# A change to a kernel

A Trainium2 kernel in raw Bass. Each change is traced through the code before it is run; then its result is given, and at the end why.

## The inputs

From the reference program:

~~~python
kernel_name = 'mk_early_fusion_d1_tok_img768_r4_7f7ecd'
~~~

The reference program's inputs, by name, type and shape:

~~~text
x: float32 [16, 3, 224, 224]
txt: float32 [16, 512, 192]
L0_tok_W: float32 [192, 768]
L0_tok_b: float32 [192]
L0_attn_W_in: float32 [192, 902]
L0_attn_conv_w: float32 [512, 4]
L0_attn_conv_b: float32 [512]
L0_attn_dt_bias: float32 [6]
L0_attn_A_log: float32 [6]
L0_attn_D: float32 [6]
L0_attn_norm_w: float32 [384]
L0_attn_W_out: float32 [384, 192]
L0_ffn_Ws: float32 [192, 9]
L0_ffn_bs: float32 [9]
L0_ffn_W1: float32 [9, 192, 768]
L0_ffn_b1: float32 [9, 768]
L0_ffn_W2: float32 [9, 768, 192]
L0_ffn_b2: float32 [9, 192]
~~~

## The kernel

This version passes the check below. Parts that the changes do not touch are left out, as marked.

~~~python
import numpy as np
from contextlib import ExitStack
import concourse.bass as bass
from concourse import mybir
TIMES = 16
N_PATCH = 196
N_TEXT = 512
POSITIONS = N_PATCH + N_TEXT
D = 192
DK0 = 128
DK1 = D - DK0
P = 128
POS_TILE = P // TIMES
GT = 3
GROUPS = -(-POSITIONS // (POS_TILE * GT))
TILES = GROUPS * GT
TOKENS = POSITIONS * TIMES
ROWS = TILES * P
D_INNER = 384
HEADS = 6
HEADDIM = 64
D_STATE = 64
PIX = 768
EXPERTS = 9
D_FF = 768
FCH = D_FF // P
# ... lines 27 to 33 stand in the diff
class Group:
    def __init__(self, j, r, cycle=2):
        self.j, self.r, self.cycle = j, r, cycle
        self.par = r % 2
    @property
    def n(self):
        return self.j * self.cycle + self.r
    def shift(self, d):
        q = self.r + d
        return Group(self.j + q // self.cycle, q % self.cycle, self.cycle)
def at_least(eng, sem, value):
    if isinstance(value, int) and value <= 0:
        return
    eng.wait_ge(sem, value)
def settle(eng, always):
    eng.sem_inc(always, 1)
class Chain:
    def __init__(self, eng, sem, n, per):
        self.eng, self.sem, self.n, self.per, self.k = eng, sem, n, per, 0
    def step(self, ins):
        self.k += 1
        ins.then_inc(self.sem, 1)
    def sync(self):
        at_least(self.eng, self.sem, self.n * self.per + self.k)
    def link(self, ins):
        self.step(ins)
        self.sync()
    def done(self):
        assert self.k == self.per, (self.k, self.per)
def build_kernel(nc, x, txt, tok_W, tok_b, W_in, conv_w, conv_b, dt_bias, A_log, D_skip, norm_w, W_out,
                 Ws, bs, W1, b1, W2, b2, out):
    f32, bf16, f16, i32 = mybir.dt.float32, mybir.dt.bfloat16, mybir.dt.float16, mybir.dt.int32
    ALU, ACT, AX = mybir.AluOpType, mybir.ActivationFunctionType, mybir.AxisListType
    h_rows = nc.dram_tensor("h_rows", (ROWS, D), f32).ap()
# ... lines 68 to 71 left out
    with ctx:
        def sb(name, shape, dt=f32):
            return ctx.enter_context(nc.sbuf_tensor(name, shape, dt))
        def sem(name):
            return ctx.enter_context(nc.semaphore(name))
# ... lines 77 to 83 left out
        ones = sb("ones", [P, P])
# ... lines 85 to 92 left out
        magnitude, magnitude_all, bits, scale, inverse = [sb(n, [P, 4]) for n in
                                                          ("magnitude", "magnitude_all", "bits", "scale", "inverse")]
        inv_h, inv_out, g_scale, neg_inv_out, inv_logit, inv_in, inv_in2 = [
            sb(n, [P, 1]) for n in ("inv_h", "inv_out", "g_scale", "neg_inv_out", "inv_logit", "inv_in", "inv_in2")]
        sizes, sizes2 = sb("sizes", [P, EXPERTS + 1]), sb("sizes2", [P, EXPERTS + 1])
        g_scale_row = sb("g_scale_row", [2, P], f16)
# ... lines 99 to 116 left out
        b1_in, b1_hi, b1_lo = sb("b1_in", [P, B1C]), sb("b1_hi", [P, B1C], f16), sb("b1_lo", [P, B1C], f16)
        B2P = EXPERTS * D // B2R
        b2_in, b2_hi, b2_lo = sb("b2_in", [B2P, B2R]), sb("b2_hi", [B2P, B2R], f16), sb("b2_lo", [B2P, B2R], f16)
        HALF = 8 * 224
        RB = 2 * 3 * 14
        ET = N_PATCH // 2
# ... lines 123 to 140 left out
        XT = [[arena[:, STAGE + (2 * r + u) * XTW:STAGE + (2 * r + u + 1) * XTW] for u in range(2)] for r in range(2)]
        patch_WT = arena[:, STAGE + 4 * XTW:STAGE + 4 * XTW + 6 * D].rearrange("p (c i d) -> p c i d", c=3, i=2)
        class Area:
            def __init__(self, at=0):
                self.at = at
            def take(self, size, parts=P):
                a = arena[0:parts, self.at:self.at + size]
                self.at += size
                assert self.at <= ARENA, self.at
# ... lines 150 to 165 stand in the diff
        n32 = k3(ar.take(GT * D), D)
        nAC = ar.take(GT * P).bitcast(f16).rearrange("p (a k t) -> p a k t", a=2, k=GT)
        nD = ar.take(GT * P // 2).bitcast(f16).rearrange("p (k t) -> p k t", k=GT)
        nE = ar.take(GT * P // 2).bitcast(f16).rearrange("p (k t) -> p k t", k=GT)
        decay_in = ar.take(GT * HEADS * TIMES)
        decay = ar.take(GT * HEADS * TIMES)
# ... lines 172 to 198 left out
        HOT = 10
        iota_q = rt.take(P // 2).bitcast(bf16)
        iota_i16 = rt.take((SLOT_TILES + 1) // 2).bitcast(bf16)[:, 0:SLOT_TILES]
        iota_i = rt.take(SLOT_TILES)
        row_p1 = rt.take(1)
        seg0, count, before, total_e, tiles_e, tile_end, slot0 = [rt.take(EXPERTS) for _ in range(7)]
# ... lines 205 to 207 left out
        at_i = rt.take(TILES * SLOT_TILES).bitcast(bf16).rearrange("p (k t i) -> p k t i", t=2, i=SLOT_TILES)
        SL = SLOT_TILES
        sums, = [rt.take(2 * SL)]
        row_f, empty, time_f, past = rt.take(SL), rt.take(SL), rt.take(SL), rt.take(SL * EXPERTS).rearrange("p (i e) -> p i e", e=EXPERTS)
# ... lines 212 to 230 left out
        ps = ctx.enter_context(nc.psum_tensor("ps", [P, 8, 512], f32))
# ... lines 232 to 236 left out
        ld_b = sem("ld_b")
        mx_v = sem("mx_v")
        mx_done = sem("mx_done")
        sc_v = sem("sc_v")
        sc_g = sem("sc_g")
        cv_hi = sem("cv_hi")
        cv_lo = sem("cv_lo")
        bias_v = sem("bias_v")
        ld_pix = sems("ld_pix", 2)
        txt_copied = sem("txt_copied")
        pad_zeroed = sem("pad_zeroed")
# ... lines 248 to 255 left out
        pix_ev_a = sem("pix_ev_a")
        pix_ev_v = sem("pix_ev_v")
        emb_mm = sem("emb_mm")
        emb_v = sem("emb_v")
        st_emb = sems("st_emb", 2)
# ... lines 261 to 303 left out
        sm_c = sem("sm_c")
        row_done = sem("row_done")
        st_rows = sems("st_rows", 2)
# ... lines 307 to 313 stand in the diff
        rt_done = sem("rt_done")
        f_ids = sem("f_ids")
        f_oids = sem("f_oids")
# ... lines 317 to 325 left out
        mix_c = sem("mix_c")
        mix_done = sem("mix_done")
        block = ctx.enter_context(nc.Block())
# ... lines 329 to 335 stand in the diff
        MX_FIRST, MX_V = 8, 13
        SC_ROUTER, SC_ALL = 18, 29
        DT_LINKS = 9 + LOG1P_TERMS - 1
        RT_COUNT, RT_SLOT = 16, 35
        SM_LINKS = 8
        WP_BANKS = ((0, 5), (5, 5), (10, 4))
        T2_BANK = (2, 3, 4)
        Y_BANK = (7, 6, 7)
        O_BANK, O_COL = (1, 1, 0), (0, D, 0)
        def pix_move(group, u, q, w0, nw_):
            src = ps[:, 1 + 3 * u + q, 0:nw_ * RB].rearrange("p (w r) -> p w r", r=RB)
            dst = XT[group.par][u].rearrange("p (r w) -> p w r", w=14)[:, w0:w0 + nw_]
            return dst, src
        def valid(group, total=GROUPS):
            n = group.n
            return not isinstance(n, int) or 0 <= n < total
        LOOP0, LOOP1 = 6, 28
        SLOT_LOOP0, SLOT_LOOP1 = 4, 92
        def pipeline(eng, step, first=-1, loop0=LOOP0, loop1=LOOP1, last=GROUPS + 3, cycle=2):
            for n in range(first, loop0):
                step(Group(n // cycle, n % cycle, cycle))
            with eng.Fori(loop0 // cycle, loop1 // cycle) as j:
                for r in range(cycle):
# ... lines 359 to 365 stand in the diff
                between()
# ... lines 367 to 375 stand in the diff
            pipeline(eng, step, -2, SLOT_LOOP0, SLOT_LOOP1, SLOT_TILES + 1, 4)
        def slot_valid(group):
            return valid(group, SLOT_TILES)
        def form_M(eng, k):
            g = G_m[:, k, :].rearrange("p (n j) -> p n j", j=TIMES).unsqueeze(1).to_broadcast([P, HEADS, POS_TILE, TIMES])
            d = decay.rearrange("p (k h j) -> p k h j", k=GT, h=HEADS)[:, k].unsqueeze(2).to_broadcast([P, HEADS, POS_TILE, TIMES])
            return eng.tensor_tensor(M_all[:, k].rearrange("p h (n j) -> p h n j", j=TIMES), g, d, ALU.mult)
        @block.sync
        def _(sp):
            sp.dma_start(patch_W, tok_W.rearrange("(a p) k -> p a k", a=2)).then_inc(ld_pw, 16)
            sp.dma_start(pix[0], x_blocks[0:RB, 0:HALF]).then_inc(ld_pix[0], 16)
            sp.dma_start(pix[1], x_blocks[0:RB, HALF:2 * HALF]).then_inc(ld_pix[1], 16)
            def load_pix(group):
                for u in range(2):
# ... lines 390 to 393 left out
                    sp.dma_start(pix[u], x_blocks[bass.ds(row0, RB), u * HALF:(u + 1) * HALF]).then_inc(ld_pix[u], 16)
            def load_stage(e):
                one = lambda ap: ap[bass.ds(e, 1)].rearrange("a p f -> p (a f)") if len(ap.shape) == 3 else ap[bass.ds(e, 1)]
                sp.dma_start(stage[:, 0:D_FF], one(W1[:, 0:DK0, :])).then_inc(ld_stage, 16)
                for i in range(2):
                    sp.dma_start(stage[i * DK1:(i + 1) * DK1, D_FF:2 * D_FF], one(W1[:, DK0:D, :])).then_inc(ld_stage, 16)
                sp.dma_start(stage[:, 2 * D_FF:STAGE].rearrange("p (a c d) -> p a c d", a=1, d=D),
                             W2.rearrange("e (c p) d -> p e c d", p=P)[:, bass.ds(e, 1)]).then_inc(ld_stage, 16)
            load_stage(0)
            load_pix(Group(0, 1))
            def patch_step(s):
# ... lines 405 to 407 left out
                if valid(prv, 8):
                    for b in range(2):
                        entry = prv.n * 2 + b
                        if not isinstance(entry, int):
                            entry = sp.snap(entry)
                        at_least(sp, emb_v, 2 * prv.n + b + 1)
                        sp.dma_start(emb_rows[:, bass.ds(entry, 1)], hp[b].unsqueeze(1)).then_inc(st_emb[b], 16)
                e = s.shift(1).n
                if not isinstance(e, int):
# ... lines 417 to 427 stand in the diff
                    row0 = sp.snap(row0)
                return dst, row0, s
            def load_h(group):
                dst, row0, s = load_rows(h_in[group.par], group, ld_h)
                at_least(sp, x32_done, group.n - 1)
                sp.dma_start(dst, h_rows[bass.ds(row0, GT * P), :].rearrange("(k p) d -> p k d", p=P)).then_inc(ld_h[group.par], 16)
            def load_res(group):
                dst, row0, s = load_rows(rows[group.par][:, :, D:2 * D], group, ld_res)
                at_least(sp, st_rows[group.par], 16 * group.j)
                sp.dma_start(dst, h_rows[bass.ds(row0, GT * P), :].rearrange("(k p) d -> p k d", p=P)).then_inc(ld_res[group.par], 16)
            def store_rows(group):
# ... lines 439 to 442 left out
                sp.dma_start(ffn_rows[bass.ds(row0, GT * P), :].rearrange("(k p) d -> p k d", p=P), rows[group.par]).then_inc(st_rows[group.par], 16)
            def step(group):
                if valid(group.shift(2)):
                    load_h(group.shift(2))
                if valid(group.shift(-3)):
                    store_rows(group.shift(-3))
                if valid(group.shift(-1)):
                    load_res(group.shift(-1))
                e = split_of(group)
                if e is not None:
                    if e + 1 < EXPERTS:
                        sp.wait_ge(cv_hi, e + 1)
                        sp.wait_ge(cv_lo, e + 1)
                        load_stage(e + 1)
                if e == 1:
                    sp.wait_ge(bias_v, 4)
                    for r, (one, two) in enumerate(((b1_hi, b2_hi), (b1_lo, b2_lo))):
                        sp.dma_start(b1_rows[r].rearrange("(p c) -> p c", c=B1C), one[:, :]).then_inc(st_b, 16)
                        sp.dma_start(b2_rows[r].rearrange("(p c) -> p c", c=B2R), two[:, :]).then_inc(st_b, 16)
# ... lines 462 to 468 stand in the diff
        @block.gpsimd
        def _(pool):
            pool.memset(zeros, 0.0).then_inc(prep_g, 1)
# ... lines 472 to 480 left out
            pool.dma_start(h_rows[TOKENS:ROWS, :].rearrange("(p a) d -> p (a d)", p=96),
                           zeros[0:96, :]).then_inc(pad_zeroed, 16)
# ... lines 483 to 489 left out
            pool.affine_select(out=later[:, :], in_=later[:, :], compare_op=ALU.is_ge, fill=0.0, base=TIMES - 1,
                               pattern=up_blocks, channel_multiplier=-1).then_inc(prep_g, 1)
            pool.affine_select(out=causal[:, :], in_=causal[:, :], compare_op=ALU.is_ge, fill=0.0, base=0,
# ... lines 493 to 506 stand in the diff
                settle(pool, settled_g)
                neg, shift, mean = {id(rs1): (neg1, shift1, mv1), id(rs2): (neg2, shift2, mv2), id(rsy): (None, None, None)}[id(dst)]
                tmp = {id(rs1): var1, id(rs2): var2, id(rsy): ms}[id(dst)]
                ch.link(pool.tensor_scalar(tmp, src, scale / times ** 2, EPS / times ** 2, ALU.mult, ALU.add))
# ... lines 511 to 520 left out
            def step(group):
                nxt, prv, pp = group.shift(1), group.shift(-1), group.shift(-2)
                if valid(prv):
                    at_least(pool, dec_done, prv.n + 1)
                    at_least(pool, Gm_done, prv.n + 1)
                    at_least(pool, y_mm, 3 * prv.n)
                    form_M(pool, 1).then_inc(M_g, 1)
                if valid(nxt):
                    at_least(pool, x32_done, nxt.n)
                if valid(nxt):
                    power(mv1.rearrange("p (k s) -> p s k", s=2)[:, 1, :], rs1, ln1_p, nxt, 1.0, ln1_c, 6 * (nxt.n + 1), X_SCALE)
                if valid(prv):
                    form_M(pool, 2).then_inc(M_g, 1)
                if valid(nxt):
                    at_least(pool, xhi_done, nxt.n + 1)
                    lo_parts(xn_h, xn32).then_inc(xlo_done, 1)
                if valid(pp):
                    at_least(pool, n32_done, pp.n)
                if valid(pp):
                    power(mv2.rearrange("p (k s) -> p s k", s=2)[:, 1, :], rs2, ln2_p, pp, 1.0, ln2_c, 6 * (pp.n + 1), X_SCALE)
                if valid(pp):
                    at_least(pool, nhi_done, pp.n + 1)
                    lo_parts(rows_h[pp.par], n32).then_inc(nlo_done, 1)
                if valid(prv):
                    power(ssq, rsy, rsy_c, prv, 1.0 / D_INNER, sq_done, 3 * (prv.n + 1))
                if valid(group):
                    at_least(pool, silu_done, 4 * group.n + 3)
                    at_least(pool, y1_done, 3 * group.n)
                    for k in range(GT):
                        ins = pool.tensor_tensor(
                            xD[:, k, :].rearrange("p (h e) -> p h e", h=HEADS),
# ... lines 552 to 557 stand in the diff
            pool.iota(iota_q, [[1, P]], base=0, channel_multiplier=0, allow_small_or_imprecise_dtypes=True).then_inc(rt_g, 1)
            pool.iota(iota_i, [[1, SL]], base=0, channel_multiplier=0, allow_small_or_imprecise_dtypes=True).then_inc(rt_g, 1)
            pool.iota(iota_i16, [[1, SL]], base=0, channel_multiplier=0, allow_small_or_imprecise_dtypes=True).then_inc(rt_g, 1)
            pool.iota(row_p1, [[1, 1]], base=1, channel_multiplier=1, allow_small_or_imprecise_dtypes=True).then_inc(rt_g, 1)
            pool.memset(earlier_rows[:, :], 1.0).then_inc(rt_g, 1)
# ... lines 563 to 568 stand in the diff
                settle(pool, settled_g)
                pool.tensor_copy(ids_in[:, t.r:t.r + 1], row_ids[:, bass.ds(t.n, 1)]).then_inc(f_ids, 1)
                pool.wait_ge(f_ids, t.n + 1)
                settle(pool, settled_g)
                pool.indirect_dma_start(tok_row[t.r], None, ffn_rows,
                                        bass.IndirectOffsetOnAxis(ap=ids_in[:, t.r:t.r + 1], axis=0),
                                        bounds_check=ROWS - 1, oob_is_err=False).then_inc(f_rows[t.r], 16)
            def scatter(t):
                at_least(pool, f_out[t.r], 16 * t.j)
                settle(pool, settled_g)
                pool.tensor_copy(ids_out[:, t.r:t.r + 1], out_ids[:, bass.ds(t.n, 1)]).then_inc(f_oids, 1)
# ... lines 580 to 582 left out
                pool.indirect_dma_start(out_rows, bass.IndirectOffsetOnAxis(ap=ids_out[:, t.r:t.r + 1], axis=0),
                                        mixed[t.par], None,
                                        bounds_check=TOKENS - 1, oob_is_err=False).then_inc(f_out[t.r], 16)
# ... lines 586 to 592 left out
        def _(act):
            act.dma_start(tok_b_bc[:, :], tok_b.rearrange("(a d) -> a d", a=1).to_broadcast([P, D])).then_inc(ld_tb, 16)
            act.dma_start(conv_bc, conv_w.rearrange("(a c) k -> a (c k)", a=1).to_broadcast([P, 2048])).then_inc(ld_w, 16)
# ... lines 596 to 603 left out
            act.dma_start(small_in[:, 0:6], A_log.rearrange("(a c) -> a c", a=1).to_broadcast([P, 6])).then_inc(ld_w, 16)
            act.dma_start(D_bc[:, :], D_skip.rearrange("(a c) -> a c", a=1).to_broadcast([P, 6])).then_inc(ld_w, 16)
# ... lines 606 to 610 left out
            act.dma_start(nw, norm_w.rearrange("(c p) -> p c", p=P), allow_slow_non_contiguous=True).then_inc(ld_w, 16)
            act.dma_start(b1_in[:, :], b1.rearrange("e f -> (e f)").rearrange("(p c) -> p c", c=B1C)).then_inc(ld_b, 16)
            act.dma_start(b2_in[:, :], b2.rearrange("e f -> (e f)").rearrange("(p c) -> p c", c=B2R)).then_inc(ld_b, 16)
# ... lines 614 to 619 stand in the diff
                    act.dma_start(WsE[DK1 + r:DK1 + r + 1, :], bs_h[:, r * EXPERTS:(r + 1) * EXPERTS]).then_inc(ld_w, 16)
            def patch_step(s):
                if valid(s, 8):
# ... lines 623 to 630 stand in the diff
                def tanh(q):
                    if not valid(group):
                        return
# ... lines 634 to 639 left out
                    if q < 3:
                        act.activation(zs[par][:, q, :], ps[:, b, 0:384], ACT.Tanh, scale=inv_in[:, 0:1])
                        act.activation(xs[par][:, q, :], ps[:, b + 1, 0:384], ACT.Tanh, scale=inv_in[:, 0:1]).then_inc(th_done, 1)
                    else:
                        act.activation(Bs[par], ps[0:D_STATE, b, 0:384], ACT.Tanh, scale=inv_in[0:D_STATE, 0:1])
                        act.activation(Cs[par], ps[0:D_STATE, b + 1, 0:384], ACT.Tanh, scale=inv_in[0:D_STATE, 0:1]).then_inc(th_done, 1)
# ... lines 646 to 660 left out
                def move_split(AC, DD, E, sem_):
                    act.activation(AC, ps[:, 0, 0:384].bitcast(f16).rearrange("p (a k t) -> p a k t", a=2, k=GT), ACT.Copy).then_inc(sem_, 1)
                    src = ps[:, 1, 0:192].bitcast(f16).rearrange("p (k t) -> p k t", k=GT)
# ... lines 664 to 677 left out
                if valid(nxt):
# ... lines 679 to 681 left out
                    for k in range(GT):
                        last = act.activation(xn32[:, k, :], h_in[nxt.par][:, k, :], ACT.Identity, scale=rs1[:, k:k + 1], bias=shift1[:, k:k + 1])
# ... lines 684 to 700 left out
                if valid(pp):
                    at_least(act, ln2_p, 4 * (pp.n + 1))
                    at_least(act, nlo_done, pp.n)
                    for k in range(GT):
                        last = act.activation(n32[:, k, :], rows[pp.par][:, k, D:2 * D], ACT.Identity, scale=rs2[:, k:k + 1], bias=shift2[:, k:k + 1])
# ... lines 706 to 720 left out
            with act.Fori(0, TILES // HOT) as j:
                k0 = act.snap(j * HOT)
                ks = bass.ds(k0, HOT)
                act.wait_ge(hot_k, j + 1)
                act.activation(at_i[:, ks, 1, :], at_i[:, ks, 1, :], ACT.Identity, scale=row_p1).then_inc(hot_p, 1)
            act.wait_ge(rt_slots, 1)
            act.activation(sums, ps[:, 0, 0:2 * SL], ACT.Copy).then_inc(rt_a, 1)
            def slot_step(t):
                if slot_valid(t):
                    at_least(act, hid_mm, t.n + 1)
                    for i, bank in enumerate((3, 1)):
                        at_least(act, lo_done[i], t.n)
                        act.activation(g32[i].rearrange("p (b f) -> p b f", b=2), ps[:, bank:bank + 2, 0:384], ACT.Gelu, scale=inv_h[:, 0:1]).then_inc(gelu_done[i], 1)
                        at_least(act, gelu_done[i], t.n + 1)
                        at_least(act, two_mm, t.n - 1)
                        act.activation(g_hi[i][t.par], g32[i], ACT.Identity, scale=g_scale[:, 0:1]).then_inc(hi_done[i], 1)
            slot_pipeline(act, slot_step)
        @block.vector
        def _(dve):
            def cut(group):
                for u in range(2):
                    at_least(dve, ld_pix[u], 16 * (group.n + 1))
                    at_least(dve, pix_T, 2 * group.n + u - 1)
                    dve.tensor_copy(pix_by_patch[u].rearrange("p (w i j) -> p w i j", i=8, j=16),
                                    pix[u].rearrange("p (i w j) -> p w i j", i=8, j=16)).then_inc(pix_cut, 1)
                    if not isinstance(group.n, int) or group.n > 0:
                        move_pixels(group.shift(-1), u)
# ... lines 748 to 756 stand in the diff
            for n, bank in enumerate((0, 7, 4)):
                dve.tensor_copy(patch_WT[:, n], ps[:, bank, 0:2 * D].rearrange("p (i d) -> p i d", i=2)).then_inc(prep_v, 1)
            ch.k = 3
            def set_scales(cols, links):
                c = Chain(dve, sc_v, 0, 0)
                c.k = links
                c.link(dve.tensor_scalar(magnitude_all[:, cols], magnitude_all[:, cols], 2.0 ** -20, 2.0 ** 60, ALU.max, ALU.min))
                c.link(dve.tensor_scalar(bits[:, cols].bitcast(i32), magnitude_all[:, cols].bitcast(i32), 0x7f800000, None, ALU.bitwise_and))
                c.step(dve.tensor_scalar(scale[:, cols].bitcast(i32), bits[:, cols].bitcast(i32), -1.0, float(268 << 23), ALU.mult, ALU.add))
                c.link(dve.tensor_scalar(inverse[:, cols], bits[:, cols], 2.0 ** -14, None, ALU.mult))
                return c
            def between():
# ... lines 769 to 785 left out
                mx = Chain(dve, mx_v, 0, 0)
# ... lines 787 to 789 left out
                mx.step(largest(sizes[:, 0:1], Wa))
                mx.step(largest(sizes[:, 1:2], Wb))
                mx.step(dve.memset(sizes[:, 2:4], 0.0))
                mx.sync()
                mx.step(largest(sizes[0:1, 2:3], in_bias))
                mx.link(largest(sizes[0:1, 3:4], bs_in[:, :]))
# ... lines 796 to 801 stand in the diff
                sc.step(dve.tensor_scalar(inv_logit[:, :], inverse[:, 0:1], 1.0 / X_SCALE, None, ALU.mult))
                sc.link(dve.tensor_scalar(inv_in[:, :], inverse[:, 1:2], 1.0 / X_SCALE, None, ALU.mult))
                sc.link(dve.tensor_tensor(inv_in2[:, :], inv_in[:, :], inv_in[:, :], ALU.mult))
                sc.step(dve.tensor_scalar(causal_s[:, :], causal[:, :], inv_in2[:, :], None, ALU.mult))
                for src_a, src_b, bias, bias_hl, by, (A, B, DD, E) in (
# ... lines 807 to 813 left out
                    dve.scalar_tensor_tensor(bias_hl[1], bias, by[0:1], bias_hl[0], ALU.mult, ALU.subtract).then_inc(bias_v, 1)
                assert sc.k == SC_ROUTER, sc.k
            def patch_step(s):
# ... lines 817 to 822 left out
                if valid(prv, 8):
                    if not valid(prv.shift(-1)):
                        dve.wait_ge(ld_tb, 16)
                    for b in range(2):
                        at_least(dve, emb_mm, 2 * prv.n + b + 1)
                        at_least(dve, st_emb[b], 16 * prv.n)
                        dve.tensor_tensor(hp[b], ps[0:ET, 7 * b, 0:2 * D].rearrange("p (f d) -> p f d", f=2),
                                          tok_b_bc[0:ET, :].unsqueeze(1).to_broadcast([ET, 2, D]), ALU.add).then_inc(emb_v, 1)
# ... lines 831 to 863 stand in the diff
                e3 = lambda t: t.rearrange("p (k e) -> p k e", k=GT)
                bc = lambda t: t.unsqueeze(2).to_broadcast([P, GT, EXPERTS])
                cd = Chain(dve, dt_c, group.n, DT_LINKS)
                def silu(q):
# ... lines 868 to 871 left out
                    if q < 3:
# ... lines 873 to 877 left out
                        dve.scalar_tensor_tensor(xs[par][:, q, :], xs[par][:, q, :], 1.0, ps[:, b + 1, 0:384], ALU.add, ALU.mult).then_inc(silu_done, 1)
                    else:
                        dve.scalar_tensor_tensor(Bs[par], Bs[par], 1.0, ps[0:D_STATE, b, 0:384], ALU.add, ALU.mult)
                        dve.scalar_tensor_tensor(Cs[par], Cs[par], 1.0, ps[0:D_STATE, b + 1, 0:384], ALU.add, ALU.mult).then_inc(silu_done, 1)
# ... lines 882 to 990 left out
                if sm_on:
                    cs.sync()
                    cs.done()
                    dve.scalar_tensor_tensor(rows[p3.par][:, :, 2 * D:ROW_W].rearrange("p k a -> p (k a)"), r_now, 0.5, pmax,
                                             ALU.is_gt, ALU.mult).then_inc(row_done, 1)
                if dt_on:
# ... lines 997 to 1007 left out
                    dve.tensor_tensor(decay_in.rearrange("p (s j) -> p s j", j=TIMES),
                                      a_.unsqueeze(2).to_broadcast([P, SH, TIMES]),
                                      causal16[:, :].unsqueeze(1).to_broadcast([P, SH, TIMES]), ALU.mult).then_inc(dec_in_done, 1)
                if valid(group):
                    at_least(dve, G_mm, group.n + 1)
                    at_least(dve, M_v, group.n)
# ... lines 1014 to 1019 stand in the diff
                    s1, s2 = scale[:, 2:3], scale[:, 3:4]
                    dve.scalar_tensor_tensor(W1B[:, e, :], stage[:, 0:D_FF], s1, W1A[:, e, :], ALU.mult, ALU.subtract)
                    dve.scalar_tensor_tensor(W1E[0:DK1, e, :], stage[0:DK1, D_FF:2 * D_FF], s1[0:DK1], W1D[0:DK1, e, :], ALU.mult, ALU.subtract)
                    dve.scalar_tensor_tensor(W2lo[:, e].rearrange("p c d -> p (c d)"), stage[:, 2 * D_FF:STAGE], s2,
                                             W2hi[:, e].rearrange("p c d -> p (c d)"), ALU.mult, ALU.subtract).then_inc(cv_lo, 1)
# ... lines 1025 to 1065 left out
            with dve.Fori(0, TILES // HOT) as j:
                k0 = dve.snap(j * HOT)
                ks = bass.ds(k0, HOT)
                dve.tensor_tensor(at_i[:, ks, 1, :], iota_i16.unsqueeze(1).to_broadcast([P, HOT, SL]),
# ... lines 1070 to 1077 stand in the diff
            rc.link(dve.tensor_scalar(expert_f, expert_f, float(EXPERTS - 1), None, ALU.min))
            rc.link(dve.tensor_copy(expert_ids, expert_f))
            dve.wait_ge(rt_a, 1)
            rc.link(dve.tensor_scalar(empty, sums[:, SL:2 * SL], 0.5, float(ROWS), ALU.is_lt, ALU.mult))
            rc.link(dve.scalar_tensor_tensor(row_f, sums[:, 0:SL], float(P), sums[:, SL:2 * SL], ALU.mult, ALU.add))
            rc.link(dve.scalar_tensor_tensor(row_f, row_f, -1.0, empty, ALU.add, ALU.add))
            rc.link(dve.tensor_copy(row_ids, row_f))
            rc.link(dve.tensor_scalar(row_tmp, row_ids, TIMES - 1, None, ALU.bitwise_and))
# ... lines 1086 to 1091 stand in the diff
            for b in range(2):
                last = dve.memset(fE[b][DK1:E_ROWS, :], X_SCALE)
            last.then_inc(rt_done, 1)
# ... lines 1095 to 1123 left out
        def _(pe):
# ... lines 1125 to 1127 left out
            for c, bank in enumerate((0, 7, 4)):
                for i in range(2):
                    for a in range(2):
                        last = nc.tensor.transpose(ps[:, bank, i * D + a * 96:i * D + (a + 1) * 96], pw[:, a, i, :, c], ident[0:96, 0:96])
            last.then_inc(prep_pe, 1)
            def patch_step(s):
                prv = s.shift(-1)
                if valid(s, 8):
                    for u in range(2):
# ... lines 1137 to 1141 left out
                        for q, (w0, nw_) in enumerate(WP_BANKS):
                            for w in range(nw_):
                                last = nc.tensor.transpose(ps[:, 1 + 3 * u + q, w * RB:(w + 1) * RB], pix_by_patch[u][:, (w0 + w) * P:(w0 + w + 1) * P], ident[0:RB, 0:RB])
                        last.then_inc(pix_T, 1)
                if valid(prv, 8):
                    at_least(pe, pix_ev_a, 2 * (prv.n + 1))
                    at_least(pe, pix_ev_v, 2 * (prv.n + 1))
                    for b in range(2):
                        at_least(pe, emb_v, 2 * (prv.n - 1) + b + 1)
                        for f in range(2):
                            for m in range(6):
                                c, u = m // 2, m % 2
                                col = (b * 3 + c) * N_PATCH + f * ET
                                last = nc.tensor.matmul(ps[0:ET, 7 * b, f * D:(f + 1) * D], XT[prv.par][u][:, col:col + ET], patch_WT[:, c, u, :],
# ... lines 1156 to 1161 left out
            def step(group):
                nxt, prv, pp, p3 = group.shift(1), group.shift(-1), group.shift(-2), group.shift(-3)
                par = group.par
                def split_T(src, sem_):
                    AC, DD = ps[:, 0, :].bitcast(f16), ps[:, 1, :].bitcast(f16)
                    for k in range(GT):
                        nc.tensor.transpose(AC[:, k * P:(k + 1) * P], src[:, k, 0:DK0], ident_h[:, :])
                        nc.tensor.transpose(AC[:, (GT + k) * P:(GT + k + 1) * P], src[:, k, D + DK1:PK], ident_h[:, :])
                        last = nc.tensor.transpose(DD[:, k * P:(k + 1) * P], src[:, k, DK0:D + DK1], ident_h[:, :])
                    last.then_inc(sem_, 1)
                def proj(group, q):
# ... lines 1173 to 1181 left out
                    for m, (T, W, n) in enumerate(((xAC[:, 0], WiA, P), (xAC[:, 0], WiB, P), (xAC[:, 1], WiA, P), (xDD, WiD, P), (xE, WiE, E_ROWS))):
                        if q < 3:
                            for i, (c0, c1) in enumerate(((0, 384), (384, PROJ))):
                                last = nc.tensor.matmul(ps[:, b + i, 0:c1 - c0], T[0:n, q], W[0:n, c0:c1], start=m == 0, stop=m == 4)
                        else:
                            for i in range(2):
                                c0 = PROJ + i * D_STATE
                                last = nc.tensor.matmul(ps[0:D_STATE, b + i, 0:384], W[0:n, c0:c0 + D_STATE], T[0:n].rearrange("p k t -> p (k t)"),
                                                        start=m == 0, stop=m == 4)
                    last.then_inc(proj_mm, 1)
                def y_tile(k):
# ... lines 1193 to 1204 left out
                    for h in range(HEADS):
                        last = nc.tensor.matmul(ps[:, Y_BANK[k], h * HEADDIM:(h + 1) * HEADDIM], M_all[:, k, h, :],
# ... lines 1207 to 1216 left out
                if valid(p3):
                    at_least(pe, t3_ev, 3 * (p3.n + 1))
                    for k in range(GT):
                        o = ps[:, 0, 384 + k * EXPERTS:384 + (k + 1) * EXPERTS]
                        for m, (T, W) in enumerate(((nAC[:, 0, k], WsA[:, :]), (nAC[:, 0, k], WsB[:, :]), (nAC[:, 1, k], WsA[:, :]),
                                                    (nD[:, k], WsD[:, :]), (nE[0:E_ROWS, k], WsE[0:E_ROWS, :]))):
                            last = nc.tensor.matmul(o, T, W, start=m == 0, stop=m == 4)
                    last.then_inc(lg_mm, 1)
                if valid(pp):
                    for k in range(GT):
                        at_least(pe, t2_ev, 3 * pp.n + k + 1)
                        for c in range(3):
                            last = nc.tensor.matmul(ps[:, O_BANK[k], O_COL[k]:O_COL[k] + D], yT[:, k, c * P:(c + 1) * P], Wo[:, c, :],
# ... lines 1230 to 1246 left out
                if valid(prv):
                    at_least(pe, t2_ev, 3 * prv.n)
                    for k in range(GT):
# ... lines 1250 to 1253 left out
                        for c in range(3):
                            last = nc.tensor.transpose(ps[:, T2_BANK[k], c * P:(c + 1) * P], y[:, k, c * P:(c + 1) * P], ident[:, :])
# ... lines 1256 to 1258 left out
                if valid(group):
                    at_least(pe, silu_done, 4 * (group.n + 1))
                    for k in range(GT):
                        last = nc.tensor.matmul(ps[:, 7, k * P:(k + 1) * P], Bs[par][:, k * P:(k + 1) * P], Cs[par][:, k * P:(k + 1) * P],
# ... lines 1263 to 1297 left out
            def slot_step(t):
                nxt, prv = t.shift(1), t.shift(-1)
                if slot_valid(t):
                    e = load_expert(t)
                    at_least(pe, fx_ev, t.n + 1)
                    T = fT[t.par]
                    at_least(pe, gelu_done[0], t.n)
                    at_least(pe, gelu_done[1], t.n)
                    for c in range(FCH):
                        for m, (W, n, r) in enumerate(((W1A, P, T[:, 0:P]), (W1A, P, T[:, P:2 * P]), (W1B, P, T[:, 0:P]),
                                                       (W1D, P, T[:, 2 * P:3 * P]), (W1E, E_ROWS, fE[t.par][0:E_ROWS, :]))):
                            for i, bank in ((1, 1), (0, 3)):
                                o = ps[:, bank + c // 3, (c % 3) * P:(c % 3 + 1) * P]
                                lhs = W[0:n, 0, c * P:(c + 1) * P] if i else W[0:n, bass.ds(e, 1), c * P:(c + 1) * P]
                                last = nc.tensor.matmul(o, lhs, r, start=m == 0, stop=m == 4)
# ... lines 1313 to 1358 left out
~~~

## The check

Each version is built for the chip and then run in the instruction-level simulator with its race detector on. The run must end, and the outputs must be finite and agree with the reference within bounds. A version can fail by a data race, a semaphore race, a deadlock, NaN or inf, wrong values, a read of memory that it has not written, or a refusal by the build. The simulator fills memory that was never written with NaN and refuses most reads of bytes that still belong to an earlier tile.

## Change 1, to the kernel above

~~~diff
--- before.py
+++ after.py
@@ -27,7 +27,7 @@
 SLOT_TILES = TOKENS // P + EXPERTS
 ROW_W = 2 * D + 1
 EPS = 1e-5
-LOG1P_TERMS = 8
+LOG1P_TERMS = 7
 X_SCALE = 2.0 ** 10
 PK = 2 * D
 E_ROWS = DK1 + 2
@@ -150,16 +150,16 @@
                 return a
         ar = Area(STAGE)
         k3 = lambda ap, w: ap.rearrange("p (k w) -> p k w", w=w)
+        zs = [k3(ar.take(GT * D_INNER), D_INNER) for _ in range(2)]
+        xs = [k3(ar.take(GT * D_INNER), D_INNER) for _ in range(2)]
+        Bs = [ar.take(GT * P, D_STATE) for _ in range(2)]
+        Cs = [ar.take(GT * P, D_STATE) for _ in range(2)]
         h_in = [k3(ar.take(GT * D), D) for _ in range(2)]
         xn32 = k3(ar.take(GT * D), D)
         xn_h = k3(ar.take(GT * D).bitcast(f16), PK)
         xAC = ar.take(GT * P).bitcast(f16).rearrange("p (a k t) -> p a k t", a=2, k=GT)
         xDD = ar.take(GT * P // 2).bitcast(f16).rearrange("p (k t) -> p k t", k=GT)
         xE = ar.take(GT * P // 2).bitcast(f16).rearrange("p (k t) -> p k t", k=GT)
-        zs = [k3(ar.take(GT * D_INNER), D_INNER) for _ in range(2)]
-        xs = [k3(ar.take(GT * D_INNER), D_INNER) for _ in range(2)]
-        Bs = [ar.take(GT * P, D_STATE) for _ in range(2)]
-        Cs = [ar.take(GT * P, D_STATE) for _ in range(2)]
         rows_flat = [ar.take(GT * ROW_W) for _ in range(2)]
         rows = [k3(r, ROW_W) for r in rows_flat]
         rows_h = [k3(r.bitcast(f16), 2 * ROW_W) for r in rows_flat]
@@ -307,7 +307,8 @@
         rt_g = sem("rt_g")
         rt_v = sem("rt_v")
         rt_a = sem("rt_a")
-        hot_i, hot_q, hot_k = sem("hot_i"), sem("hot_q"), sem("hot_k")
+        hot_i, hot_q = sem("hot_i"), sem("hot_q")
+        hot_k = sem("hot_k")
         hot_p = sem("hot_p")
         rt_count = sem("rt_count")
         rt_slots = sem("rt_slots")
@@ -329,7 +330,7 @@
         def pair(q):
             return 2 + 2 * (q % 2)
         x_blocks = x.rearrange("b c (h i) w -> (b c h) (i w)", i=16)
-        emb_rows = h_rows[0:N_PATCH * TIMES, :].rearrange("(f p b) d -> p b f d", f=2, b=TIMES)
+        emb_rows = h_rows[N_TEXT * TIMES:TOKENS, :].rearrange("(f p b) d -> p b f d", f=2, b=TIMES)
         out_rows = out.rearrange("b n d -> (b n) d")
         N_SMALL_LOADS = 21
         PREP_V = 17
@@ -359,7 +360,7 @@
                     step(Group(j, r, cycle))
             for n in range(loop1, last):
                 step(Group(n // cycle, n % cycle, cycle))
-        def patch_pipeline(eng, step, between=None):
+        def patch_pipeline(eng, step, between=None, later_on=None):
             step(Group(0, 0))
             step(Group(0, 1))
             if between:
@@ -367,9 +368,12 @@
             with eng.Fori(1, 3) as j:
                 step(Group(j, 0))
                 step(Group(j, 1))
-            for n in range(6, 9):
-                step(Group(n // 2, n % 2))
-        SPLIT_AT = [-1, 0, 1, 2, 3, 4, 5, LOOP1, LOOP1 + 1]
+            step(Group(3, 0))
+            if later_on:
+                later_on()
+            step(Group(3, 1))
+            step(Group(4, 0))
+        SPLIT_AT = [0, 1, 2, 3, 4, 5, LOOP1, LOOP1 + 1, LOOP1 + 2]
         def split_of(group):
             return SPLIT_AT.index(group.n) if isinstance(group.n, int) and group.n in SPLIT_AT else None
         def slot_pipeline(eng, step):
@@ -417,11 +421,6 @@
                     e = sp.snap(e)
                 at_least(sp, mx_done, s.n + 1)
                 load_stage(e if not isinstance(e, int) or e < EXPERTS else 0)
-            patch_pipeline(sp, patch_step)
-            sp.wait_ge(pad_zeroed, 16)
-            sp.wait_ge(st_emb[0], 16 * 8)
-            sp.wait_ge(st_emb[1], 16 * 8)
-            sp.wait_ge(txt_copied, 16)
             def load_rows(dst, group, s):
                 row0 = group.n * (GT * P)
                 if not isinstance(row0, int):
@@ -462,7 +461,13 @@
                     sp.wait_ge(st_b, 64)
                     sp.dma_start(W1E[DK1:E_ROWS, :, :].rearrange("a e f -> a (e f)"), b1_rows).then_inc(ld_experts, 16)
                     sp.dma_start(b2h[:, :, :].rearrange("a e f -> a (e f)"), b2_rows).then_inc(ld_experts, 16)
-            load_h(Group(0, 0))
+            def first_rows():
+                sp.wait_ge(txt_copied, 16)
+                load_h(Group(0, 0))
+            patch_pipeline(sp, patch_step, None, first_rows)
+            sp.wait_ge(pad_zeroed, 16)
+            sp.wait_ge(st_emb[0], 16 * 8)
+            sp.wait_ge(st_emb[1], 16 * 8)
             pipeline(sp, step)
             for r in range(4):
                 sp.wait_ge(f_out[r], 16 * ((SLOT_TILES - r + 3) // 4))
@@ -493,14 +498,12 @@
                                pattern=blocks, channel_multiplier=1).then_inc(prep_g, 1)
             pool.iota(iota9p9[:, :], [[1, EXPERTS]], base=9, channel_multiplier=0,
                       allow_small_or_imprecise_dtypes=True).then_inc(prep_g, 1)
-            pool.wait_ge(ld_pix[1], 16)
-            pool.dma_start(h_rows[N_PATCH * TIMES:TOKENS, :].rearrange("(n b) d -> n b d", b=TIMES),
+            pool.wait_ge(ld_pix[1], 16 * 4)
+            pool.dma_start(h_rows[0:N_TEXT * TIMES, :].rearrange("(n b) d -> n b d", b=TIMES),
                            txt.rearrange("b n d -> n b d")).then_inc(txt_copied, 16)
             RMAX = bass.bass_isa.ReduceOp.max
             pool.wait_ge(mx_v, MX_FIRST)
             pool.partition_all_reduce(magnitude_all[:, 0:2], magnitude[:, 0:2], P, RMAX).then_inc(sc_g, 1)
-            pool.wait_ge(mx_v, MX_V)
-            pool.partition_all_reduce(magnitude_all[:, 2:4], magnitude[:, 2:4], P, RMAX).then_inc(sc_g, 1)
             def power(src, dst, sem_, group, scale, ready, count, times=1.0):
                 ch = Chain(pool, sem_, group.n, 2 if dst is rsy else 4)
                 at_least(pool, ready, count)
@@ -552,6 +555,9 @@
                             xs[group.par][:, k, :].rearrange("p (h e) -> p h e", h=HEADS),
                             D_bc[:, :].unsqueeze(2).to_broadcast([P, HEADS, HEADDIM]), ALU.mult)
                     ins.then_inc(xD_done, 1)
+                if isinstance(group.n, int) and group.n == -1:
+                    pool.wait_ge(mx_v, MX_V)
+                    pool.partition_all_reduce(magnitude_all[:, 2:4], magnitude[:, 2:4], P, RMAX).then_inc(sc_g, 1)
             pipeline(pool, step)
             pool.wait_ge(st_rows[0], 16 * (GROUPS // 2))
             pool.wait_ge(st_rows[1], 16 * (GROUPS // 2))
@@ -563,6 +569,11 @@
             pool.wait_ge(rt_g, 5)
             pool.affine_select(out=earlier_rows[:, :], in_=earlier_rows[:, :], compare_op=ALU.is_gt, fill=0.0, base=0,
                                pattern=[[1, P]], channel_multiplier=-1).then_inc(rt_g, 1)
+            with pool.Fori(0, TILES // HOT) as j:
+                k0 = pool.snap(j * HOT)
+                ks = bass.ds(k0, HOT)
+                pool.wait_ge(hot_i, j + 1)
+                pool.tensor_tensor(at_i[:, ks, 0, :], at_i[:, ks, 1, :], iota_i16[:, ks].unsqueeze(2).to_broadcast([P, HOT, SL]), ALU.mult).then_inc(hot_k, 1)
             pool.wait_ge(rt_done, 1)
             def gather(t):
                 at_least(pool, mix_done, t.n - 3)
@@ -614,6 +625,7 @@
             def between():
                 act.wait_ge(ld_w, 16 * N_SMALL_LOADS)
                 act.activation(neg_A[:, :], small_in[:, 0:6], ACT.Exp).then_inc(prep_a, 1)
+            def later_on():
                 act.wait_ge(bias_v, 2)
                 for r in range(2):
                     act.dma_start(WiE[DK1 + r:DK1 + r + 1, :], in_bias_h[:, r, :]).then_inc(ld_w, 16)
@@ -623,8 +635,10 @@
                     for u in range(2):
                         act.wait_ge(pix_T, s.n * 2 + u + 1)
                         at_least(act, emb_mm, 2 * (s.n - 1))
-                        act.activation(*pix_move(s, u, 0, *WP_BANKS[0]), ACT.Copy).then_inc(pix_ev_a, 1)
-            patch_pipeline(act, patch_step, between)
+                        for q in (0, 1):
+                            last = act.activation(*pix_move(s, u, q, *WP_BANKS[q]), ACT.Copy)
+                        last.then_inc(pix_ev_a, 1)
+            patch_pipeline(act, patch_step, between, later_on)
             def step(group):
                 nxt, prv, pp, p3 = group.shift(1), group.shift(-1), group.shift(-2), group.shift(-3)
                 par = group.par
@@ -748,9 +762,7 @@
             def move_pixels(group, u):
                 at_least(dve, pix_T, group.n * 2 + u + 1)
                 at_least(dve, emb_mm, 2 * (group.n - 1))
-                for q in (1, 2):
-                    last = dve.tensor_copy(*pix_move(group, u, q, *WP_BANKS[q]))
-                last.then_inc(pix_ev_v, 1)
+                dve.tensor_copy(*pix_move(group, u, 2, *WP_BANKS[2])).then_inc(pix_ev_v, 1)
             ch = Chain(dve, prep_v, 0, 0)
             cut(Group(0, 0))
             dve.wait_ge(prep_pe, 1)
@@ -796,6 +808,8 @@
                 mx.step(dve.tensor_reduce(magnitude[:, 1:2], sizes[:, 0:3], AX.X, ALU.max))
                 mx.step(dve.tensor_tensor(magnitude[:, 0:1], magnitude[:, 0:1], sizes[:, 3:4], ALU.max))
                 assert mx.k == MX_FIRST, mx.k
+                mx.sync()
+            def split_small():
                 dve.wait_ge(sc_g, 1)
                 sc = set_scales(slice(0, 2), 0)
                 s0, s1 = scale[:, 0:1], scale[:, 1:2]
@@ -831,33 +845,34 @@
                 at_least(dve, ld_stage, 64 * (s.n + 1))
                 dve.tensor_reduce(sizes[:, bass.ds(s.n, 1)], stage[:, 0:2 * D_FF], AX.X, ALU.max, apply_absolute_value=True)
                 dve.tensor_reduce(sizes2[:, bass.ds(s.n, 1)], stage[:, 2 * D_FF:STAGE], AX.X, ALU.max, apply_absolute_value=True).then_inc(mx_done, 1)
-            patch_pipeline(dve, patch_step, between)
-            dve.wait_ge(ld_b, 32)
-            dve.wait_ge(mx_done, EXPERTS)
-            mx = Chain(dve, mx_v, 0, 0)
-            mx.k = MX_FIRST
-            dve.wait_ge(sc_v, SC_ROUTER)
-            mx.step(dve.memset(sizes2[:, EXPERTS:EXPERTS + 1], 0.0))
-            mx.link(dve.tensor_reduce(sizes[:, EXPERTS:EXPERTS + 1], b1_in[:, :], AX.X, ALU.max, apply_absolute_value=True))
-            mx.link(dve.tensor_reduce(sizes2[0:B2P, EXPERTS:EXPERTS + 1], b2_in[:, :], AX.X, ALU.max, apply_absolute_value=True))
-            mx.step(dve.tensor_reduce(magnitude[:, 2:3], sizes[:, :], AX.X, ALU.max))
-            mx.step(dve.tensor_reduce(magnitude[:, 3:4], sizes2[:, :], AX.X, ALU.max))
-            assert mx.k == MX_V, mx.k
-            dve.wait_ge(sc_g, 2)
-            sc = set_scales(slice(2, 4), SC_ROUTER)
-            sc.step(dve.tensor_scalar(inv_h[:, :], inverse[:, 2:3], 1.0 / X_SCALE, None, ALU.mult))
-            sc.link(dve.tensor_scalar(g_scale[:, :], scale[:, 2:3], 2.0 ** -7, 2.0 ** 15, ALU.mult, ALU.min))
-            sc.link(dve.tensor_scalar(g_scale[:, :], g_scale[:, :], 2.0 ** -14, None, ALU.max))
-            sc.step(dve.tensor_scalar(g_scale_row[:, :], ones[0:2, :], g_scale[0:2, :], None, ALU.mult))
-            sc.link(dve.reciprocal(inv_out[:, :], g_scale[:, :]))
-            sc.link(dve.tensor_scalar(inv_out[:, :], inv_out[:, :], inverse[:, 3:4], None, ALU.mult))
-            sc.step(dve.tensor_scalar(neg_inv_out[:, :], inv_out[:, :], -1.0, None, ALU.mult))
-            assert sc.k == SC_ALL, sc.k
-            for src, hi, lo, by, n in ((b1_in, b1_hi, b1_lo, scale[:, 2:3], P), (b2_in, b2_hi, b2_lo, scale[:, 3:4], B2P)):
-                sc.link(dve.tensor_scalar(hi[:, :], src[:, :], by[0:n], None, ALU.mult))
-                dve.scalar_tensor_tensor(lo[:, :], src[:, :], by[0:n], hi[:, :], ALU.mult, ALU.subtract).then_inc(bias_v, 1)
+            patch_pipeline(dve, patch_step, between, split_small)
             dve.memset(xE[DK1:E_ROWS], X_SCALE)
             dve.memset(nE[DK1:E_ROWS], X_SCALE).then_inc(prep_v, 1)
+            def expert_scales():
+                dve.wait_ge(ld_b, 32)
+                dve.wait_ge(mx_done, EXPERTS)
+                mx = Chain(dve, mx_v, 0, 0)
+                mx.k = MX_FIRST
+                dve.wait_ge(sc_v, SC_ROUTER)
+                mx.step(dve.memset(sizes2[:, EXPERTS:EXPERTS + 1], 0.0))
+                mx.link(dve.tensor_reduce(sizes[:, EXPERTS:EXPERTS + 1], b1_in[:, :], AX.X, ALU.max, apply_absolute_value=True))
+                mx.link(dve.tensor_reduce(sizes2[0:B2P, EXPERTS:EXPERTS + 1], b2_in[:, :], AX.X, ALU.max, apply_absolute_value=True))
+                mx.step(dve.tensor_reduce(magnitude[:, 2:3], sizes[:, :], AX.X, ALU.max))
+                mx.step(dve.tensor_reduce(magnitude[:, 3:4], sizes2[:, :], AX.X, ALU.max))
+                assert mx.k == MX_V, mx.k
+                dve.wait_ge(sc_g, 2)
+                sc = set_scales(slice(2, 4), SC_ROUTER)
+                sc.step(dve.tensor_scalar(inv_h[:, :], inverse[:, 2:3], 1.0 / X_SCALE, None, ALU.mult))
+                sc.link(dve.tensor_scalar(g_scale[:, :], scale[:, 2:3], 2.0 ** -7, 2.0 ** 15, ALU.mult, ALU.min))
+                sc.link(dve.tensor_scalar(g_scale[:, :], g_scale[:, :], 2.0 ** -14, None, ALU.max))
+                sc.step(dve.tensor_scalar(g_scale_row[:, :], ones[0:2, :], g_scale[0:2, :], None, ALU.mult))
+                sc.link(dve.reciprocal(inv_out[:, :], g_scale[:, :]))
+                sc.link(dve.tensor_scalar(inv_out[:, :], inv_out[:, :], inverse[:, 3:4], None, ALU.mult))
+                sc.step(dve.tensor_scalar(neg_inv_out[:, :], inv_out[:, :], -1.0, None, ALU.mult))
+                assert sc.k == SC_ALL, sc.k
+                for src, hi, lo, by, n in ((b1_in, b1_hi, b1_lo, scale[:, 2:3], P), (b2_in, b2_hi, b2_lo, scale[:, 3:4], B2P)):
+                    sc.link(dve.tensor_scalar(hi[:, :], src[:, :], by[0:n], None, ALU.mult))
+                    dve.scalar_tensor_tensor(lo[:, :], src[:, :], by[0:n], hi[:, :], ALU.mult, ALU.subtract).then_inc(bias_v, 1)
             def step(group):
                 nxt, prv, pp, p3 = group.shift(1), group.shift(-1), group.shift(-2), group.shift(-3)
                 par = group.par
@@ -1014,6 +1029,8 @@
                     at_least(dve, M_g, 2 * group.n)
                     dve.tensor_tensor(G_m, ps[:, 7, 0:384].rearrange("p (k t) -> p k t", k=GT),
                                       causal_s[:, :].unsqueeze(1).to_broadcast([P, GT, P]), ALU.mult).then_inc(Gm_done, 1)
+                if isinstance(group.n, int) and group.n == -1:
+                    expert_scales()
                 e = split_of(group)
                 if e is not None:
                     dve.wait_ge(cv_hi, e + 1)
@@ -1070,8 +1087,6 @@
                                   slot_i[:, ks].unsqueeze(2).to_broadcast([P, HOT, SL]), ALU.is_equal).then_inc(hot_i, 1)
                 dve.tensor_tensor(at_q[:, ks, :], iota_q.unsqueeze(1).to_broadcast([P, HOT, P]),
                                   slot_q[:, ks].unsqueeze(2).to_broadcast([P, HOT, P]), ALU.is_equal).then_inc(hot_q, 1)
-                dve.wait_ge(hot_i, j + 1)
-                dve.tensor_tensor(at_i[:, ks, 0, :], at_i[:, ks, 1, :], iota_i16[:, ks].unsqueeze(2).to_broadcast([P, HOT, SL]), ALU.mult).then_inc(hot_k, 1)
             rc.link(dve.tensor_tensor(past, iota_i.unsqueeze(2).to_broadcast([P, SL, EXPERTS]),
                                       tile_end.unsqueeze(1).to_broadcast([P, SL, EXPERTS]), ALU.is_ge))
             rc.link(dve.tensor_reduce(expert_f, past, AX.X, ALU.add))
@@ -1086,6 +1101,10 @@
             rc.link(dve.tensor_copy(time_f, row_tmp))
             rc.link(dve.tensor_scalar(row_tmp, row_ids, 4, None, ALU.logical_shift_right))
             rc.link(dve.tensor_copy(row_f, row_tmp))
+            rc.step(dve.tensor_scalar(empty, row_f, N_TEXT - 0.5, -float(POSITIONS), ALU.is_gt, ALU.mult))
+            rc.link(dve.tensor_scalar(sums[:, 0:SL], row_f, POSITIONS - 0.5, float(POSITIONS), ALU.is_gt, ALU.mult))
+            rc.link(dve.scalar_tensor_tensor(empty, empty, float(N_PATCH), sums[:, 0:SL], ALU.add, ALU.add))
+            rc.link(dve.tensor_tensor(row_f, row_f, empty, ALU.add))
             rc.link(dve.scalar_tensor_tensor(row_f, time_f, float(POSITIONS), row_f, ALU.mult, ALU.add))
             dve.tensor_copy(out_ids, row_f).then_inc(rt_done, 1)
             dve.wait_ge(rt_done, 1)
~~~

### Trace

1. Hunks in order.
- `LOG1P_TERMS` 8 to 7, and through it `DT_LINKS`.
- Arena order: `zs`, `xs`, `Bs`, `Cs` come before `h_in`, `xn32`, `xn_h`, `xAC`, `xDD`, `xE`.
- `hot_k` is declared on its own line.
- `emb_rows` moves to the tail of `h_rows`, text to the head (pool DMA, which now waits `ld_pix[1]` 64).
- `patch_pipeline` gains `later_on` after step 6; `SPLIT_AT` moves one step later.
- sync: the first `load_h` moves into the patch pipeline behind `txt_copied`.
- gpsimd: the second all-reduce moves to the end of step -1; a new loop makes plane 0 of `at_i`.
- scalar: bias-row DMAs move to `later_on`; pixel moves q = 0, 1.
- vector: pixel move q = 2 only; `split_small` and `expert_scales` are cut out; four ops are added for the output position.

2. Series length. `DT_LINKS = 9 + LOG1P_TERMS - 1` goes from 16 to 15, and `cd` takes it as its `per`. The series lines are left out; one fewer late term is a small numerical change, and the count follows the constant by formula.

3. Arena. `XTW` is the width of a view with w=14 and r=RB=84, so 1176 words. XT takes 4704 words after `STAGE` and `patch_WT` adds 1152, ending at 5856. New: `zs` ends at 2304, `xs` 4608, `Bs` 5376, `Cs` 6144. `h_in[0]` is 6144 to 6720, beyond 5856. Does the early `load_h` overwrite live XT or weights? It does not. `rows_flat` keeps its old offset because the same pieces come before it. Where `pix`, `hp` and `Wa` live is left out.
`zs` and `xs` now cover XT. Their first writer is tanh, after group 0's projection, which PE issues after all embedding matmuls. MATMULs complete in program order per the Trainium skill's TensorE page, so that overwrite is ordered.

4. DRAM rows. `TOKENS` is 708*16 = 11328; text is 0 to 8192, patches 8192 to 11328, which is 2*98*16 = 3136 rows. The early load reads rows 0 to 383 after `sp.wait_ge(txt_copied, 16)`. Group 1 is loaded in step -1, after the `pad_zeroed` and both `st_emb` waits. Group 21 starts at row 8064 and spans the seam; all its writers have been waited for. No unordered DRAM read is found.

5. Does `pool.wait_ge(ld_pix[1], 64)` deadlock? The fourth load feeds patch group 3. Before, the vector engine stopped at `sc_g` in `between` after step 1; now it stops only in `split_small`, after step 6. So loads 0 to 3 finish, pool issues the text copy, sees `mx_v` 8 and sends `sc_g` 1. Sync stops for `txt_copied` after its step 6, also past load 3. Scalar stops for `bias_v` 2 after its step 6, by when it has given the pixels of groups 0 to 6 that vector's step 6 can need. `split_small` gives those two increments. No cycle.

6. `mx_v`: pool waits 8, and increments 9 to 13 come only in `expert_scales`, after vector has waited `sc_g` 1. The wait cannot be met by mixed increments. The added `mx.sync()` also finishes the reads of `sizes[:, 0:3]` before step 2 reuses column 2.

7. Second all-reduce. Pool's step -1 first does group 0's `power` and low halves, then waits `mx_v` 13. Vector's step -1 does its group 0 work, then `expert_scales` raises 9 to 13 and waits `sc_g` 2. Pool's earlier work needs vector's step -1 parts, which precede `expert_scales`. If scalar waited for `SC_ALL` before its group 0 normalisation there would be a cycle; that wait, if any, is in left-out lines. Printed lines show only `inv_in` needed by tanh, an `SC_ROUTER` product. The cycle is not supported.

8. `SPLIT_AT` is 0..5, 28, 29, 30. The static steps are -1..5 and 28..32, so all nine occur. Sync loads stage e+1 at 0..5, 28 and 29; split 8 is at 30. First split: at step 0, after `expert_scales` in step -1. Does the routing area overwrite a stage still being read at step 30? Pool writes it after `st_rows` reach 240 each. Group 29's store occurs at sync step 32 and its `row_done` comes from vector step 32, behind the conversion on a strict FIFO queue, and vector waited `cv_hi` 9. Ordered.

9. Pixel moves. Banks are 1+3u+q: scalar takes 1, 2 and 4, 5; vector takes 3 and 6. They share no bank, and together cover windows 0..13. Each semaphore still gets one increment per half, so PE's `2 * (prv.n + 1)` waits hold. Scalar's increment is on the second move; its queue is FIFO. The embedding outputs use banks 0 and 7.

10. Bias rows. `in_bias_h` is written before `bias_v` 2, then DMAed into `WiE`. The `between` wait on `ld_w` 16*21 precedes these further DMAs, so they cannot satisfy it early. `split_small` uses names whose definitions are left out.

11. `at_i` loop. TILES is 90, nine trips of 10. Trip 0: vector writes plane 1, `hot_i` 1; pool multiplies into plane 0, `hot_k` 1; scalar then rewrites plane 1 after `wait_ge(hot_k, 1)`. Trip 4 uses slices 40..49 and waits for 5; trip 8 uses 80..89 and waits for 9. Does scalar overwrite what pool reads? Its `hot_k` wait closes that. `iota_i16` is pool's own write, covered by `rt_g` 5. Operands are SBUF, legal for GpSimd, and values to 89 are exact in bf16. Pool blocks on `rt_done` only after the loop, so PE, scalar and vector can proceed to the sums.

12. Output position. Text p=0: flag 0, `empty` = 196, giving 196; p=511 gives 707. Patch p=512: -708+196 = -512, giving 0; p=707 gives 195. Empty slots: row id 0-1+11520 = 11519, p=719, time 15; shift -708+196+708 = 196, giving 915, then 15*708+915 = 11535, above `TOKENS - 1`, dropped. The `step` then `link` waits through both counts before `empty` and `sums` are read. `sums` is free: its earlier readers were linked. The recurrence mask works in blocks of `TIMES` inside a position, so moving positions does not alter results.

13. `xE` and `nE` memsets now precede `expert_scales` and still raise `prep_v` once. The XT range does not reach them.

14. No fault follows from the printed lines. The riskiest new access is the early DMA into `h_in[0]` during patch work, closed by the reordered `zs`..`Cs` takes (6144 against 5856) and by `sp.wait_ge(txt_copied, 16)`. Remaining risk is in left-out placements and in scalar's waits around `SC_ALL`. The forecast is a pass.

Verdict before the run: it passes the check (chance of passing: 80 in 100).

### Result

The version passed the check.

## Why change 1 passed

A near version failed with a data race:

~~~text
RaceCondition: Single-core race (core 0)
WRITE(sizes) without proper synchronization with prior op READ(sizes) which is DVE instruction #41, but this WRITE is only synchronized with DVE instructions through #40.
Prior Instruction I-2414 : DVE TensorReduce wait:S[mx_v]>=6 out=[dt.float32@magnitude_set+1:[[4, 128], [1, 1]]] in=[dt.float32@sizes_set:[[10, 128], [1, 3]]] op=AluOpType.max axis=AxisListType.X  update:S[mx_v]++1
Current Instruction I-2478 : DVE TensorReduce out=[dt.float32@sizes_set:R[DVE_tmp_2481][[10, 128], [1, 1]]] in=[dt.float32@arena_set:[[23948, 128], [1, 1536]]] op=AluOpType.max axis=AxisListType.X apply_absolute_value=True 
~~~

From that version to this one (the hunks that bear on the fault; 7 others are left out):

~~~diff
--- before.py
+++ after.py
@@ -803,4 +809,5 @@
                 mx.step(dve.tensor_tensor(magnitude[:, 0:1], magnitude[:, 0:1], sizes[:, 3:4], ALU.max))
                 assert mx.k == MX_FIRST, mx.k
+                mx.sync()
             def split_small():
                 dve.wait_ge(sc_g, 1)
~~~

The easiest place to break was the vector engine's hand-over from `between` to the looped `patch_step`. The seventh `mx_v` increment belongs to the reduce of `sizes[:, 0:3]` into `magnitude[:, 1:2]`. The loop's first trip, `s.n` = 2, writes `sizes[:, bass.ds(s.n, 1)]`, column 2 of that read.

In the kernel before the change, `dve.wait_ge(sc_g, 1)` stood directly after those steps. Pool raises `sc_g` only after `pool.wait_ge(mx_v, MX_FIRST)`, so it covered the read. The change moves that wait into `split_small`, after patch step 6. The added `mx.sync()` waits for `mx_v` 8 in its place, covering both last steps before the loop.

The near version lacks `mx.sync()`. Its message names the pair. I-2414 is the reduce over `[1, 3]` of `sizes`, waiting `mx_v` 6 and raising it once. I-2478 is the reduce of 1536 `arena` words into a register-held column of `sizes`, synchronized only through DVE instruction #40, one short of #41. The deciding rule comes from the message: the checker requires a wait or an explicit drain even between a read and a later write on the vector engine.

Whether the near version would give wrong data on a chip is not run.

The trace in hindsight. The forecast was right. Step 6 decided it: `mx.sync()` "finishes the reads of `sizes[:, 0:3]` before step 2 reuses column 2", exactly the near version's pair, though step 14 ranked the early `h_in[0]` load as riskier. Step 3 is false in "`zs` and `xs` now cover XT": they end at 4608, XT at 4704, so its last 96 words lie under `Bs[0]`; tanh writes that too. Steps 2, 5, 7 and 10 leaned on left-out lines. The result settles, for the simulator, step 7's possible cycle around `SC_ALL` and step 2's `per` count, and the seven-term series stays within bounds on the test's inputs.

To carry over. When a cross-engine wait is moved later, list the earlier same-engine reads it also covered, and check that another completion wait stands before the first write that reuses those bytes, register-indexed columns included.
